# A change to a kernel

A Trainium2 kernel in raw Bass. Each change is traced through the code before it is run; then its result is given, and at the end why.

## The inputs

From the reference program:

~~~python
kernel_name = 'mk_cond_resid_d2_seqx_r8_168db9'
~~~

The reference program's inputs, by name, type and shape:

~~~text
x: float32 [16, 128, 128]
fside_Bx8_0: float32 [16, 8]
condB_sharedgateprob: float32 [16]
itok_B_0_8: int32 [16]
L0_cond_Wg: float32 [8, 128, 512]
L0_cond_Wu: float32 [8, 128, 512]
L0_cond_Wd: float32 [8, 512, 128]
L0_cond_Sg: float32 [128, 512]
L0_cond_Su: float32 [128, 512]
L0_cond_Sd: float32 [512, 128]
L1_cond_W1: float32 [10, 128, 32]
L1_cond_b1: float32 [10, 32]
L1_cond_W2: float32 [10, 32, 128]
L1_cond_b2: float32 [10, 128]
L1_cond_gamma: float32 [10, 128]
L1_cond_beta: float32 [10, 128]
~~~

## The kernel

This version passes the check below. Lines that stand in the diff are not repeated here, as marked.

~~~python
from contextlib import ExitStack
import concourse.bass as bass
from concourse import mybir
P = 128
B, S, D = 16, 128, 128
NE, F = 9, 512
CHUNKS = F // P
TILES = 4
BATCHES = B // TILES
N = BATCHES * S
A = 32
LANGS = 10
LAG = 3
# ... lines 14 to 20 stand in the diff
HIDDEN_RESCALE = H_SCALE / (W_SCALE * X_SCALE)
OUT_RESCALE = 1.0 / (W_SCALE * H_SCALE)
F32 = mybir.dt.float32
F16 = mybir.dt.float16
I32 = mybir.dt.int32
# ... lines 26 to 39 stand in the diff
def build(nc, xT, weights, gates, language, w1, w2b2, b1, affine, out):
    with ExitStack() as ctx:
        def sb(name, shape, dt):
            return ctx.enter_context(nc.sbuf_tensor(name, shape, dt))
        def bank(name):
            return ctx.enter_context(nc.psum_tensor(name, [P, N], F32))
        def sem(name):
            return ctx.enter_context(nc.semaphore(name))
        x_full = sb("x_full", [P, TILES * N], F32)
        x_hi = sb("x_hi", [P, TILES * N], F16)
        x_lo = sb("x_lo", [P, TILES * N], F16)
        gx_hi = sb("gx_hi", [P, GX_SLOTS * N], F16)
        gx_lo = sb("gx_lo", [P, GX_SLOTS * N], F16)
        w_full = sb("w_full", [P, NE * W_COLS], F32)
        w_hi = sb("w_hi", [P, NE * W_COLS], F16)
        w_lo = sb("w_lo", [P, NE * W_COLS], F16)
        warm = sb("warm", [P, F], F16)
        gates_in = sb("gates_in", [P, B * NE], F32)
        rest = sb("rest", [P, B], F32)
        coef = sb("coef", [P, NE * B], F32)
        silu = sb("silu", [P, 2 * N], F32)
        hidden = sb("hidden", [P, 2 * N], F32)
        h_hi = sb("h_hi", [P, CHUNKS * N], F16)
        h_lo = sb("h_lo", [P, CHUNKS * N], F16)
        ident = sb("ident", [P, P], F32)
        ids = sb("ids", [1, B], I32)
        w1_sb = sb("w1_sb", [P, BATCHES * A], F32)
        w2b2_sb = sb("w2b2_sb", [A + 1, BATCHES * D], F32)
        b1_sb = sb("b1_sb", [A, BATCHES], F32)
        affine_sb = sb("affine_sb", [P, B * 2 * D], F32)
        x2T = sb("x2T", [P, N], F32)
        adapt_h = sb("adapt_h", [A + 1, N], F32)
        x2 = sb("x2", [P, N], F32)
        x2_beta = sb("x2_beta", [P, N], F32)
        y = sb("y", [P, N], F32)
        scaled = sb("scaled", [P, N], F32)
        result = sb("result", [P, TILES * N], F32)
        stats = sb("stats", [P, BATCHES * 6], F32)
        mean_sum = sb("mean_sum", [P, BATCHES], F32)
        mean_diff = sb("mean_diff", [P, BATCHES], F32)
        dev_sum = sb("dev_sum", [P, BATCHES], F32)
        between = sb("between", [P, BATCHES], F32)
        mean = sb("mean", [P, BATCHES], F32)
        var_eps = sb("var_eps", [P, BATCHES], F32)
        rstd = sb("rstd", [P, BATCHES], F32)
        minus_half = sb("minus_half", [P, BATCHES], F32)
        gate_ps = [bank("gate_ps0"), bank("gate_ps1")]
        up_ps = [bank("up_ps0"), bank("up_ps1")]
        moe_ps = [bank("moe_ps0"), bank("moe_ps1")]
        adapt_ps = bank("adapt_ps")
# ... lines 90 to 98 stand in the diff
        w0_loaded = [sem(f"w0_loaded{i}") for i in range(3)]
        w_loaded = [sem(f"w_loaded{e}") for e in range(1, NE)]
        adapter_loaded = sem("adapter_loaded")
        affine_loaded = sem("affine_loaded")
        stored = sem("stored")
        warm_ready = sem("warm_ready")
        coef_ready = sem("coef_ready")
        rest_ready = sem("rest_ready")
        x_hi_ready = sem("x_hi_ready")
        x_lo_ready = sem("x_lo_ready")
        x_rest_hi_ready = sem("x_rest_hi_ready")
        x_rest_ready = sem("x_rest_ready")
        w_hi_ready = sem("w_hi_ready")
        w_lo_ready = sem("w_lo_ready")
        gx_hi_ready = sem("gx_hi_ready")
        gx_lo_ready = sem("gx_lo_ready")
        gate_done = sem("gate_done")
        up_done = sem("up_done")
        down_done = sem("down_done")
        silu_ready = sem("silu_ready")
        hidden_ready = sem("hidden_ready")
        h_hi_ready = sem("h_hi_ready")
        h_lo_ready = sem("h_lo_ready")
        ident_zeroed = sem("ident_zeroed")
        consts_ready = sem("consts_ready")
        ones_ready = sem("ones_ready")
        x2T_ready = sem("x2T_ready")
        adapt_done = sem("adapt_done")
        x2_transposed = sem("x2_transposed")
        adapt_h_ready = sem("adapt_h_ready")
        x2_ready = sem("x2_ready")
        back_done = sem("back_done")
        y_ready = sem("y_ready")
        stats_ready = sem("stats_ready")
        halves_ready = sem("halves_ready")
        between_ready = sem("between_ready")
        mean_ready = sem("mean_ready")
        var_eps_ready = sem("var_eps_ready")
        rstd_ready = sem("rstd_ready")
        x2_beta_ready = sem("x2_beta_ready")
        scaled_ready = sem("scaled_ready")
        result_ready = sem("result_ready")
        def cols(tensor, index, width, rows=P):
            return tensor[0:rows, index * width:(index + 1) * width]
        def expert_w(tensor, e, third, f):
# ... lines 144 to 149 stand in the diff
        @block.sync
        def _(sp):
            sp.dma_start(cols(x_full, 0, N), xT[0]).then_inc(x_loaded[0], 16)
            for third in range(2):
                sp.dma_start(cols(w_full, third, F), weights[0, :, third * F:(third + 1) * F]).then_inc(w0_loaded[third], 16)
            sp.dma_start(cols(x_full, 1, N), xT[1]).then_inc(x_loaded[1], 16)
            sp.dma_start(cols(w_full, 2, F), weights[0, :, 2 * F:]).then_inc(w0_loaded[2], 16)
            for e in range(1, NE):
                sp.dma_start(cols(w_full, e, W_COLS), weights[e]).then_inc(w_loaded[e - 1], 16)
                if e in (2, 3):
                    sp.dma_start(cols(x_full, e, N), xT[e]).then_inc(x_loaded[e], 16)
            sp.wait_ge(ids_loaded, 16)
            def load_adapter(t):
                for q in range(BATCHES):
                    lang = sp.value_load(ids[0:1, t * BATCHES + q:t * BATCHES + q + 1], min_val=0, max_val=LANGS - 1)
                    one = bass.ds(lang, 1)
                    sp.dma_start(cols(w1_sb, q, A), w1[one].rearrange("l h a -> (l h) a")).then_inc(adapter_loaded, 16)
                    sp.dma_start(cols(w2b2_sb, q, D, A + 1),
                                 w2b2[one].rearrange("l a h -> (l a) h")).then_inc(adapter_loaded, 16)
                    sp.dma_start(b1_sb[:, q:q + 1], b1[one].rearrange("l a o -> (l a) o")).then_inc(adapter_loaded, 16)
            load_adapter(0)
            for b in range(B):
# ... lines 172 to 251 stand in the diff
            pe.wait_ge(warm_ready, 1)
            for _ in range(WARM_UP):
                nc.tensor.matmul(moe_ps[0][:, :], warm[:, 0:P], warm[:, :], start=True, stop=True)
# ... lines 255 to 294 stand in the diff
            act.dma_start(gates_in[:, :], gates.to_broadcast([P, B * NE])).then_inc(gates_loaded, 16)
            act.dma_start(ids[:, :], language).then_inc(ids_loaded, 16)
            def gated_x_hi(g, q):
                t, e = GROUPS[g]
                batch = t * BATCHES + q
                if t > 0 and e == 0 and q == 0:
                    act.wait_ge(x_loaded[t], 16)
                nc.scalar.activation(gx_part(gx_hi, g, q), cols(x_full, batch, S), ACT.Copy,
                                     scale=coef[:, e * B + batch:e * B + batch + 1]).then_inc(gx_hi_ready, 1)
            def weight_hi(e, third):
                if e == 0:
                    act.wait_ge(w0_loaded[third], 16)
                elif third == 0:
                    act.wait_ge(w_loaded[e - 1], 16)
                nc.scalar.activation(cols(w_hi, 3 * e + third, F), cols(w_full, 3 * e + third, F), ACT.Copy,
                                     scale=W_SCALE).then_inc(w_hi_ready, 1)
            def silu_of(n):
# ... lines 312 to 333 stand in the diff
            act.wait_ge(coef_ready, 1)
            for q in range(BATCHES):
                gated_x_hi(0, q)
            weight_hi(0, 1)
            for n in range(LAST + 1):
                silu_of(n)
                if n == 0:
                    weight_hi(0, 2)
                if n > 0:
                    hidden_hi(n - 1)
                if n in W_AT:
# ... lines 345 to 361 stand in the diff
                t, e = GROUPS[g]
                batch = t * BATCHES + q
                dve.wait_ge(gx_hi_ready, gx_count[g, q])
                nc.vector.scalar_tensor_tensor(out=gx_part(gx_lo, g, q), in0=cols(x_full, batch, S),
                                               scalar=coef[:, e * B + batch:e * B + batch + 1],
                                               in1=gx_part(gx_hi, g, q), op0=ALU.mult,
                                               op1=ALU.subtract).then_inc(gx_lo_ready, 1)
            def weight_lo(e, third):
                dve.wait_ge(w_hi_ready, 3 * e + third + 1)
                nc.vector.scalar_tensor_tensor(out=cols(w_lo, 3 * e + third, F), in0=cols(w_full, 3 * e + third, F),
                                               scalar=W_SCALE, in1=cols(w_hi, 3 * e + third, F), op0=ALU.mult,
                                               op1=ALU.subtract).then_inc(w_lo_ready, 1)
            def hidden_of(n):
                dve.wait_ge(silu_ready, n + 1)
# ... lines 376 to 444 stand in the diff
            nc.vector.tensor_tensor(cols(x_lo, 0, N), cols(x_full, 0, N), cols(x_hi, 0, N),
                                    ALU.subtract).then_inc(x_lo_ready, 1)
            weight_lo(0, 0)
            dve.wait_ge(coef_ready, 1)
            for q in range(BATCHES):
                gated_x_lo(0, q)
# ... lines 451 to 459 stand in the diff
                    hidden_lo(n - 1)
                if n in W_AT:
# ... lines 462 to 485 stand in the diff
            shared_in = gates_in[:, B * (NE - 1):]
            nc.gpsimd.tensor_scalar(rest[:, :], shared_in, -X_SCALE, X_SCALE, ALU.mult,
                                    ALU.add).then_inc(rest_ready, 1)
            nc.gpsimd.tensor_scalar(coef[:, (NE - 1) * B:], shared_in, X_SCALE, None, ALU.mult)
            pool.wait_ge(rest_ready, 1)
            per_expert = coef[:, 0:(NE - 1) * B].rearrange("p (e b) -> p e b", b=B)
            nc.gpsimd.tensor_tensor(per_expert, gates_in[:, 0:B * (NE - 1)].rearrange("p (b e) -> p e b", b=B),
                                    rest[:, :].rearrange("p (o b) -> p o b", o=1).to_broadcast([P, NE - 1, B]),
                                    ALU.mult).then_inc(coef_ready, 1)
            for t in range(1, TILES):
                pool.wait_ge(x_loaded[t], 16)
                nc.gpsimd.tensor_copy(cols(x_hi, t, N), cols(x_full, t, N)).then_inc(x_rest_hi_ready, 1)
                pool.wait_ge(x_rest_hi_ready, t)
                nc.gpsimd.tensor_tensor(cols(x_lo, t, N), cols(x_full, t, N), cols(x_hi, t, N),
                                        ALU.subtract).then_inc(x_rest_ready, 1)
            nc.gpsimd.memset(ident[:, :], 0.0).then_inc(ident_zeroed, 1)
            nc.gpsimd.memset(minus_half[:, :], -0.5).then_inc(ident_zeroed, 1)
            pool.wait_ge(ident_zeroed, 2)
            nc.gpsimd.affine_select(out=ident[:, :], in_=ident[:, :], compare_op=ALU.not_equal, fill=1.0, base=0,
                                    pattern=[[-1, P]], channel_multiplier=1).then_inc(consts_ready, 1)
            affine_v = affine_sb[:, :].rearrange("p (q two h) -> p q two h", two=2, h=D)
# ... lines 507 to 521 stand in the diff
    import concourse.bacc as bacc
    from concourse.bass_utils import run_bass_kernel_spmd
    a = {name: np.asarray(value) for name, value in inputs.items()}
    wg = np.concatenate([a["L0_cond_Wg"], a["L0_cond_Sg"][None]])
    wu = np.concatenate([a["L0_cond_Wu"], a["L0_cond_Su"][None]])
    wd = np.concatenate([a["L0_cond_Wd"], a["L0_cond_Sd"][None]])
    wd = wd.reshape(NE, CHUNKS, P, D).transpose(0, 2, 1, 3).reshape(NE, P, F)
    arrays = {
        "xT": a["x"].reshape(TILES, N, D).transpose(0, 2, 1),
        "weights": np.concatenate([wg, wu, wd], axis=2),
        "gates": np.concatenate([a["fside_Bx8_0"].reshape(1, -1), a["condB_sharedgateprob"].reshape(1, B)], axis=1),
        "language": a["itok_B_0_8"].reshape(1, B),
        "w1": a["L1_cond_W1"],
        "w2b2": np.concatenate([a["L1_cond_W2"], a["L1_cond_b2"][:, None]], axis=1),
        "b1": a["L1_cond_b1"][:, :, None],
        "affine": np.concatenate([a["L1_cond_gamma"], a["L1_cond_beta"]], axis=1),
    }
    nc = bacc.Bacc("TRN2", target_bir_lowering=False, num_devices=1)
    args = []
    for name in list(arrays):
        arrays[name] = np.ascontiguousarray(arrays[name])
        args.append(nc.dram_tensor(name, arrays[name].shape, mybir.dt.from_np(arrays[name].dtype),
                                   kind="ExternalInput").ap())
    out = nc.dram_tensor(_OUT, (TILES, S, BATCHES, D), F32, kind="ExternalOutput").ap()
    build(nc, *args, out)
    done = run_bass_kernel_spmd(nc, [arrays], core_ids=[0])
    return done.results[0][_OUT].transpose(0, 2, 1, 3).reshape(B, S, D)
~~~

## The check

Each version is built for the chip and then run in the instruction-level simulator with its race detector on. The run must end, and the outputs must be finite and agree with the reference within bounds. A version can fail by a data race, a semaphore race, a deadlock, NaN or inf, wrong values, a read of memory that it has not written, or a refusal by the build. The simulator fills memory that was never written with NaN and refuses most reads of bytes that still belong to an earlier tile.

## Change 1, to the kernel above

~~~diff
--- before.py
+++ after.py
@@ -14,7 +14,9 @@
 LN_EPS = 1e-5
 WARM_UP = 9
 W_COLS = 3 * F
-GX_SLOTS = 3
+GX_SLOTS = 4
+HALF = N // 2
+SPLIT = 3
 W_SCALE = 64.0
 X_SCALE = 8.0
 H_SCALE = 32.0
@@ -26,14 +28,24 @@
 ALU = mybir.AluOpType
 ACT = mybir.ActivationFunctionType
 GROUPS = [(t, e) for e in range(NE) for t in (0, 1)] + [(2, e) for e in range(NE)] + [(3, e) for e in range(NE)]
-STEPS = [(t, e, f) for t, e in GROUPS for f in range(CHUNKS)]
+WHOLE = [(t, e, f, 0, N) for t, e in GROUPS[:len(GROUPS) - SPLIT] for f in range(CHUNKS)]
+HALVES = [(TILES - 1, e, f, at, HALF) for at in (0, HALF) for e in range(NE - SPLIT, NE) for f in range(CHUNKS)]
+STEPS = WHOLE + HALVES
 LAST = len(STEPS) - 1
-DOWN_STEP = {t: max(n for n, (u, _, _) in enumerate(STEPS) if u == t) + LAG for t in range(TILES)}
-JOB_AT = [DOWN_STEP[0] + 1, DOWN_STEP[0] + 21, DOWN_STEP[2] + 1]
+def group_of(n):
+    return GROUPS.index(STEPS[n][:2])
+def down_step(t, at):
+    return max(n for n, s in enumerate(STEPS) if s[0] == t and s[3] <= at < s[3] + s[4]) + LAG
+JOBS = [(0, 0, BATCHES, down_step(0, 0) + 1), (1, 0, BATCHES, down_step(0, 0) + 21),
+        (2, 0, BATCHES, down_step(2, 0) + 1), (TILES - 1, 0, BATCHES // 2, down_step(TILES - 1, 0) + 1)]
+TAIL = (TILES - 1, BATCHES // 2, BATCHES // 2)
+BEFORE = [sum(job[2] for job in JOBS[:j]) for j in range(len(JOBS) + 1)]
 GX_AT = {}
 for g in range(2, len(GROUPS)):
     for q in range(BATCHES):
-        GX_AT.setdefault(max(CHUNKS * (g - 1) - 1 + q, 0), []).append((g, q))
+        ahead = g - (len(GROUPS) - SPLIT - 1)
+        at = len(WHOLE) - 10 + 10 * (ahead * BATCHES + q) // 16 if ahead >= 0 else CHUNKS * (g - 1) - 1 + q
+        GX_AT.setdefault(max(at, 0), []).append((g, q))
 GX_AT[1] = [(1, 0), (1, 1)]
 GX_AT[2] = [(1, 2), (1, 3)]
 W_AT = {2 * CHUNKS * e + s: (e + 1, third) for e in range(NE - 1) for third, s in enumerate((2, 4, 6))}
@@ -90,9 +102,9 @@
         x2_ps = bank("x2_ps")
         back_ps = adapt_ps
         last_tile = TILES - 1
-        last_moe_ps = moe_ps[last_tile % 2]
-        tail_in_ps = [adapt_ps, moe_ps[0], x2_ps, last_moe_ps]
-        tail_y_ps = gate_ps + up_ps
+        last_moe_ps = moe_ps[0]
+        tail_in_ps = [adapt_ps, moe_ps[1]]
+        tail_y_ps = [gate_ps[0], up_ps[0]]
         gates_loaded = sem("gates_loaded")
         ids_loaded = sem("ids_loaded")
         x_loaded = [sem(f"x_loaded{t}") for t in range(TILES)]
@@ -144,6 +156,12 @@
             return cols(tensor, (e * 3 + third) * CHUNKS + f, P)
         def gx_part(tensor, g, q):
             return cols(tensor, (g % GX_SLOTS) * BATCHES + q, S)
+        def moe_bank(t, at):
+            return moe_ps[0] if at > 0 else moe_ps[t % 2]
+        def h_slot(tensor, n):
+            return tensor[:, n % CHUNKS * N:n % CHUNKS * N + STEPS[n][4]]
+        def pair_slot(tensor, n):
+            return tensor[:, n % 2 * N:n % 2 * N + STEPS[n][4]]
         gx_order = [(0, q) for q in range(BATCHES)] + [gq for n in sorted(GX_AT) for gq in GX_AT[n]]
         gx_count = {gq: i + 1 for i, gq in enumerate(gx_order)}
         block = ctx.enter_context(nc.Block())
@@ -172,80 +190,89 @@
                 lang = sp.value_load(ids[0:1, b:b + 1], min_val=0, max_val=LANGS - 1)
                 sp.dma_start(cols(affine_sb, b, 2 * D),
                              affine[bass.ds(lang, 1)].to_broadcast([P, 2 * D])).then_inc(affine_loaded, 16)
-            for t in range(TILES - 1):
-                sp.wait_ge(back_done, t + 1)
-                load_adapter(t + 1)
-                sp.wait_ge(result_ready, BATCHES * (t + 1))
-                sp.dma_start(out[t].rearrange("s b h -> s (b h)"), cols(result, t, N)).then_inc(stored, 16)
-            sp.wait_ge(result_ready, BATCHES * last_tile + BATCHES // 2)
-            sp.dma_start(out[last_tile, :, 0:BATCHES // 2].rearrange("s b h -> s (b h)"),
-                         cols(result, 2 * last_tile, N // 2)).then_inc(stored, 16)
-            sp.wait_ge(stored, 16 * (TILES - 1 + 2))
+            for j, (t, first, count, _) in enumerate(JOBS):
+                if t < last_tile:
+                    sp.wait_ge(back_done, j + 1)
+                    load_adapter(t + 1)
+                sp.wait_ge(result_ready, BEFORE[j + 1])
+                sp.dma_start(out[t, :, first:first + count].rearrange("s b h -> s (b h)"),
+                             result[:, t * N + first * S:t * N + (first + count) * S]).then_inc(stored, 16)
+            sp.wait_ge(result_ready, B - 1)
+            sp.dma_start(out[last_tile, :, BATCHES - 2], cols(result, B - 2, S)).then_inc(stored, 16)
+            sp.wait_ge(stored, 16 * (len(JOBS) + 2))
         @block.tensor
         def _(pe):
             def gate(n):
-                t, e, f = STEPS[n]
-                hi, lo, psum = expert_w(w_hi, e, 0, f), expert_w(w_lo, e, 0, f), gate_ps[n % 2][:, :]
+                t, e, f, at, width = STEPS[n]
+                hi, lo, psum = expert_w(w_hi, e, 0, f), expert_w(w_lo, e, 0, f), gate_ps[n % 2][:, 0:width]
+                x_at = slice(t * N + at, t * N + at + width)
                 if f == 0 and t == 0:
                     pe.wait_ge(w_hi_ready, 3 * e + 1)
                 if n > 1:
                     pe.wait_ge(silu_ready, n - 1)
                 if n == 0:
                     pe.wait_ge(x_hi_ready, 1)
-                nc.tensor.matmul(psum, hi, cols(x_hi, t, N), start=True, stop=False)
+                nc.tensor.matmul(psum, hi, x_hi[:, x_at], start=True, stop=False)
                 if n == 0:
                     pe.wait_ge(x_lo_ready, 1)
-                nc.tensor.matmul(psum, hi, cols(x_lo, t, N), start=False, stop=False)
+                nc.tensor.matmul(psum, hi, x_lo[:, x_at], start=False, stop=False)
                 if f == 0 and t == 0:
                     pe.wait_ge(w_lo_ready, 3 * e + 1)
-                nc.tensor.matmul(psum, lo, cols(x_hi, t, N), start=False, stop=True).then_inc(gate_done, 1)
+                nc.tensor.matmul(psum, lo, x_hi[:, x_at], start=False, stop=True).then_inc(gate_done, 1)
             def up(n):
-                t, e, f = STEPS[n]
-                g = n // CHUNKS
-                hi, lo, psum = expert_w(w_hi, e, 1, f), expert_w(w_lo, e, 1, f), up_ps[n % 2][:, :]
+                t, e, f, at, width = STEPS[n]
+                g = group_of(n)
+                hi, lo, psum = expert_w(w_hi, e, 1, f), expert_w(w_lo, e, 1, f), up_ps[n % 2][:, 0:width]
+                gx_at = slice(g % GX_SLOTS * N + at, g % GX_SLOTS * N + at + width)
                 if f == 0 and t == 0:
                     pe.wait_ge(w_hi_ready, 3 * e + 2)
                 if f == 0:
                     pe.wait_ge(gx_hi_ready, gx_count[g, BATCHES - 1])
                 if n > 1:
                     pe.wait_ge(hidden_ready, n - 1)
-                nc.tensor.matmul(psum, hi, cols(gx_hi, g % GX_SLOTS, N), start=True, stop=False)
+                nc.tensor.matmul(psum, hi, gx_hi[:, gx_at], start=True, stop=False)
                 if f == 0:
                     pe.wait_ge(gx_lo_ready, gx_count[g, BATCHES - 1])
-                nc.tensor.matmul(psum, hi, cols(gx_lo, g % GX_SLOTS, N), start=False, stop=False)
+                nc.tensor.matmul(psum, hi, gx_lo[:, gx_at], start=False, stop=False)
                 if f == 0 and t == 0:
                     pe.wait_ge(w_lo_ready, 3 * e + 2)
-                nc.tensor.matmul(psum, lo, cols(gx_hi, g % GX_SLOTS, N), start=False, stop=True).then_inc(up_done, 1)
+                nc.tensor.matmul(psum, lo, gx_hi[:, gx_at], start=False, stop=True).then_inc(up_done, 1)
             def down(n):
-                t, e, f = STEPS[n]
-                hi, lo, psum = expert_w(w_hi, e, 2, f), expert_w(w_lo, e, 2, f), moe_ps[t % 2][:, :]
+                t, e, f, at, width = STEPS[n]
+                hi, lo, psum = expert_w(w_hi, e, 2, f), expert_w(w_lo, e, 2, f), moe_bank(t, at)[:, at:at + width]
+                hi_slot, lo_slot = h_slot(h_hi, n), h_slot(h_lo, n)
                 if f == 0 and t == 0:
                     pe.wait_ge(w_lo_ready, 3 * e + 3)
                 if f == 0 and e == 0 and t > 1:
                     pe.wait_ge(x2T_ready, t - 1)
-                start, stop = e == 0 and f == 0, e == NE - 1 and f == CHUNKS - 1
+                if f == 0 and at > 0:
+                    pe.wait_ge(x2T_ready, 3)
+                start = f == 0 and e == (NE - SPLIT if at > 0 else 0)
+                stop = e == NE - 1 and f == CHUNKS - 1
                 pe.wait_ge(h_hi_ready, n + 1)
-                nc.tensor.matmul(psum, hi, cols(h_hi, f, N), start=start, stop=False)
-                nc.tensor.matmul(psum, lo, cols(h_hi, f, N), start=False, stop=False)
+                nc.tensor.matmul(psum, hi, hi_slot, start=start, stop=False)
+                nc.tensor.matmul(psum, lo, hi_slot, start=False, stop=False)
                 pe.wait_ge(h_lo_ready, n + 1)
-                nc.tensor.matmul(psum, hi, cols(h_lo, f, N), start=False, stop=stop).then_inc(down_done, 1)
-            def adapter_in(t):
-                pe.wait_ge(x2T_ready, t + 1)
+                nc.tensor.matmul(psum, hi, lo_slot, start=False, stop=stop).then_inc(down_done, 1)
+            def adapter_in(j):
+                t, first, count, _ = JOBS[j]
+                pe.wait_ge(x2T_ready, j + 1)
                 pe.wait_ge(adapter_loaded, 16 * 3 * BATCHES * (t + 1))
-                if t > 0:
-                    pe.wait_ge(y_ready, BATCHES * t)
-                    pe.wait_ge(x2_ready, t)
-                for q in range(BATCHES):
+                if j > 0:
+                    pe.wait_ge(y_ready, BEFORE[j])
+                    pe.wait_ge(x2_ready, j)
+                for q in range(first, first + count):
                     last = nc.tensor.matmul(cols(adapt_ps, q, S, A), cols(w1_sb, q, A), cols(x2T, q, S),
                                             start=True, stop=True)
                 last.then_inc(adapt_done, 1)
                 pe.wait_ge(consts_ready, 1)
-                for q in range(BATCHES):
+                for q in range(first, first + count):
                     last = nc.tensor.transpose(cols(x2_ps, q, S), cols(x2T, q, S), ident[:, :])
                 last.then_inc(x2_transposed, 1)
-            def adapter_back(t):
-                pe.wait_ge(adapt_h_ready, BATCHES * (t + 1))
-                for q in range(BATCHES):
+            def adapter_back(j):
+                _, first, count, _ = JOBS[j]
+                pe.wait_ge(adapt_h_ready, BEFORE[j + 1])
+                for q in range(first, first + count):
                     last = nc.tensor.matmul(cols(back_ps, q, S), cols(adapt_h, q, S, A + 1),
                                             cols(w2b2_sb, q, D, A + 1), start=True, stop=True)
                 last.then_inc(back_done, 1)
@@ -255,40 +282,34 @@
             gate(0)
             gate(1)
             for n in range(LAST + 1):
-                t, e, f = STEPS[n]
-                if f == 0 and n < 2 * CHUNKS * NE and t == 1 and e == 0 or f == 0 and n >= 2 * CHUNKS * NE and e == 0:
+                t, e, f, _, _ = STEPS[n]
+                if t > 0 and e == 0 and f == 0:
                     pe.wait_ge(x_rest_ready, t)
                 if n > 1:
                     gate(n)
                 up(n)
                 if n >= LAG:
                     down(n - LAG)
-                for job, at in enumerate(JOB_AT):
+                for j, (_, _, _, at) in enumerate(JOBS):
                     if n == at + 1:
-                        adapter_in(job)
+                        adapter_in(j)
                     if n == at + 4:
-                        adapter_back(job)
+                        adapter_back(j)
             for n in range(LAST + 1 - LAG, LAST + 1):
                 down(n)
-            pe.wait_ge(adapter_loaded, 16 * 3 * BATCHES * TILES)
-            for q in range(BATCHES):
-                pe.wait_ge(x2T_ready, last_tile + q + 1)
-                nc.tensor.matmul(tail_in_ps[q][0:A, 0:S], cols(w1_sb, q, A), cols(x2T, q, S),
+            _, first, count = TAIL
+            pe.wait_ge(y_ready, BEFORE[-1])
+            for i, q in enumerate(range(first, first + count)):
+                pe.wait_ge(x2T_ready, len(JOBS) + i + 1)
+                nc.tensor.matmul(tail_in_ps[i][0:A, 0:S], cols(w1_sb, q, A), cols(x2T, q, S),
                                  start=True, stop=True).then_inc(adapt_done, 1)
-            for q in range(BATCHES):
-                nc.tensor.matmul(tail_y_ps[q][:, 0:D], cols(x2T, q, S), ident[:, :], start=True, stop=False,
+                nc.tensor.transpose(cols(x2_ps, q, S), cols(x2T, q, S), ident[:, :]).then_inc(x2_transposed, 1)
+            for i, q in enumerate(range(first, first + count)):
+                nc.tensor.matmul(tail_y_ps[i][:, 0:D], cols(x2T, q, S), ident[:, :], start=True, stop=False,
                                  is_transpose=True)
-                pe.wait_ge(adapt_h_ready, BATCHES * last_tile + q + 1)
-                nc.tensor.matmul(tail_y_ps[q][:, 0:D], cols(adapt_h, q, S, A + 1), cols(w2b2_sb, q, D, A + 1),
+                pe.wait_ge(adapt_h_ready, BEFORE[-1] + i + 1)
+                nc.tensor.matmul(tail_y_ps[i][:, 0:D], cols(adapt_h, q, S, A + 1), cols(w2b2_sb, q, D, A + 1),
                                  start=False, stop=True).then_inc(back_done, 1)
-            pe.wait_ge(affine_loaded, 16 * B)
-            for q in range(BATCHES):
-                beta = slice((last_tile * BATCHES + q) * 2 * D + D, (last_tile * BATCHES + q + 1) * 2 * D)
-                nc.tensor.matmul(cols(x2_ps, q, S), cols(x2T, q, S), ident[:, :], start=True, stop=False,
-                                 is_transpose=True)
-                last = nc.tensor.matmul(cols(x2_ps, q, S), adapt_h[A:A + 1, q * S:(q + 1) * S],
-                                        affine_sb[A:A + 1, beta], start=False, stop=True)
-            last.then_inc(x2_transposed, 1)
         @block.scalar
         def _(act):
             nc.scalar.preload_act_table(ACT.Silu)
@@ -312,22 +333,24 @@
                 act.wait_ge(gate_done, n + 1)
                 if n > 1:
                     act.wait_ge(hidden_ready, n - 1)
-                nc.scalar.activation(cols(silu, n % 2, N), gate_ps[n % 2][:, :], ACT.Silu,
+                nc.scalar.activation(pair_slot(silu, n), gate_ps[n % 2][:, 0:STEPS[n][4]], ACT.Silu,
                                      scale=1.0 / W_SCALE).then_inc(silu_ready, 1)
             def hidden_hi(n):
                 act.wait_ge(hidden_ready, n + 1)
-                nc.scalar.activation(cols(h_hi, n % CHUNKS, N), cols(hidden, n % 2, N), ACT.Copy).then_inc(h_hi_ready, 1)
-            def adapter_relu(t):
-                act.wait_ge(adapt_done, t + 1)
+                nc.scalar.activation(h_slot(h_hi, n), pair_slot(hidden, n), ACT.Copy).then_inc(h_hi_ready, 1)
+            def adapter_relu(j):
+                t, first, count, _ = JOBS[j]
+                act.wait_ge(adapt_done, j + 1)
                 act.wait_ge(adapter_loaded, 16 * 3 * BATCHES * (t + 1))
-                for q in range(BATCHES):
+                for q in range(first, first + count):
                     nc.scalar.activation(cols(adapt_h, q, S, A), cols(adapt_ps, q, S, A), ACT.Relu,
                                          bias=b1_sb[:, q:q + 1]).then_inc(adapt_h_ready, 1)
-                act.wait_ge(x2_transposed, t + 1)
-                if t > 0:
-                    act.wait_ge(x2_beta_ready, t)
-                    act.wait_ge(y_ready, BATCHES * t)
-                nc.scalar.activation(x2[:, :], x2_ps[:, :], ACT.Copy).then_inc(x2_ready, 1)
+                act.wait_ge(x2_transposed, j + 1)
+                if j > 0:
+                    act.wait_ge(x2_beta_ready, j)
+                    act.wait_ge(y_ready, BEFORE[j])
+                part = slice(first * S, (first + count) * S)
+                nc.scalar.activation(x2[:, part], x2_ps[:, part], ACT.Copy).then_inc(x2_ready, 1)
             act.wait_ge(x_loaded[0], 16)
             nc.scalar.activation(cols(x_hi, 0, N), cols(x_full, 0, N), ACT.Copy).then_inc(x_hi_ready, 1)
             weight_hi(0, 0)
@@ -345,17 +368,17 @@
                     weight_hi(*W_AT[n])
                 for g, q in GX_AT.get(n, ()):
                     gated_x_hi(g, q)
-                for job, at in enumerate(JOB_AT):
+                for j, (_, _, _, at) in enumerate(JOBS):
                     if n == at + 2:
-                        adapter_relu(job)
+                        adapter_relu(j)
             hidden_hi(LAST)
-            for q in range(BATCHES):
-                act.wait_ge(adapt_done, last_tile + q + 1)
-                nc.scalar.activation(cols(adapt_h, q, S, A), tail_in_ps[q][0:A, 0:S], ACT.Relu,
+            _, first, count = TAIL
+            for i, q in enumerate(range(first, first + count)):
+                act.wait_ge(adapt_done, len(JOBS) + i + 1)
+                nc.scalar.activation(cols(adapt_h, q, S, A), tail_in_ps[i][0:A, 0:S], ACT.Relu,
                                      bias=b1_sb[:, q:q + 1]).then_inc(adapt_h_ready, 1)
-            act.wait_ge(result_ready, BATCHES * TILES)
-            act.dma_start(out[last_tile, :, BATCHES // 2:].rearrange("s b h -> s (b h)"),
-                          cols(result, 2 * TILES - 1, N // 2)).then_inc(stored, 16)
+            act.wait_ge(result_ready, B)
+            act.dma_start(out[last_tile, :, BATCHES - 1], cols(result, B - 1, S)).then_inc(stored, 16)
         @block.vector
         def _(dve):
             def gated_x_lo(g, q):
@@ -376,69 +399,73 @@
                 if n > 1:
                     dve.wait_ge(h_lo_ready, n - 1)
                 dve.wait_ge(up_done, n + 1)
-                nc.vector.scalar_tensor_tensor(out=cols(hidden, n % 2, N), in0=cols(silu, n % 2, N),
-                                               scalar=HIDDEN_RESCALE, in1=up_ps[n % 2][:, :], op0=ALU.mult,
+                nc.vector.scalar_tensor_tensor(out=pair_slot(hidden, n), in0=pair_slot(silu, n),
+                                               scalar=HIDDEN_RESCALE, in1=up_ps[n % 2][:, 0:STEPS[n][4]], op0=ALU.mult,
                                                op1=ALU.mult).then_inc(hidden_ready, 1)
             def hidden_lo(n):
                 dve.wait_ge(h_hi_ready, n + 1)
-                nc.vector.tensor_tensor(cols(h_lo, n % CHUNKS, N), cols(hidden, n % 2, N), cols(h_hi, n % CHUNKS, N),
-                                        ALU.subtract).then_inc(h_lo_ready, 1)
-            def moe_out(t):
-                dve.wait_ge(down_done, DOWN_STEP[t] - LAG + 1)
-                if t > 0:
-                    dve.wait_ge(x2_transposed, t)
+                nc.vector.tensor_tensor(h_slot(h_lo, n), pair_slot(hidden, n), h_slot(h_hi, n), ALU.subtract).then_inc(h_lo_ready, 1)
+            def moe_out(j):
+                t, first, count, _ = JOBS[j]
+                dve.wait_ge(down_done, down_step(t, first * S) - LAG + 1)
+                if j > 0:
+                    dve.wait_ge(x2_transposed, j)
                 nc.vector.scalar_tensor_tensor(out=x2T[:, :], in0=moe_ps[t % 2][:, :], scalar=OUT_RESCALE,
                                                in1=cols(x_full, t, N), op0=ALU.mult,
                                                op1=ALU.add).then_inc(x2T_ready, 1)
-            def norm_stats(t, q):
-                done = t * BATCHES + q + 1
-                if q == 0:
-                    dve.wait_ge(back_done, t + 1)
-                    dve.wait_ge(x2_ready, t + 1)
+            def norm_stats(j, i):
+                q = JOBS[j][1] + i
+                if i == 0:
+                    dve.wait_ge(back_done, j + 1)
+                    dve.wait_ge(x2_ready, j + 1)
                 nc.vector.tensor_tensor(cols(y, q, D), cols(back_ps, q, D), cols(x2, q, D),
                                         ALU.add).then_inc(y_ready, 1)
-                dve.wait_ge(y_ready, done)
+                dve.wait_ge(y_ready, BEFORE[j] + i + 1)
                 nc.vector.bn_stats(cols(stats, q, 6), cols(y, q, D)).then_inc(stats_ready, 1)
-            def norm_moments(t):
+            def norm_moments(j, first, count):
+                part = slice(first, first + count)
                 half = stats[:, :].rearrange("p (q s) -> p q s", s=6)
-                mean_even, dev_even, mean_odd, dev_odd = half[:, :, 1], half[:, :, 2], half[:, :, 4], half[:, :, 5]
-                dve.wait_ge(stats_ready, BATCHES * (t + 1))
-                nc.vector.tensor_tensor(mean_sum[:, :], mean_even, mean_odd, ALU.add).then_inc(halves_ready, 1)
-                nc.vector.tensor_tensor(mean_diff[:, :], mean_even, mean_odd, ALU.subtract).then_inc(halves_ready, 1)
-                nc.vector.scalar_tensor_tensor(out=dev_sum[:, :], in0=dev_even, scalar=D * LN_EPS, in1=dev_odd,
+                mean_even, dev_even = half[:, part, 1], half[:, part, 2]
+                mean_odd, dev_odd = half[:, part, 4], half[:, part, 5]
+                dve.wait_ge(stats_ready, BEFORE[j] + count)
+                nc.vector.tensor_tensor(mean_sum[:, part], mean_even, mean_odd, ALU.add).then_inc(halves_ready, 1)
+                nc.vector.tensor_tensor(mean_diff[:, part], mean_even, mean_odd, ALU.subtract).then_inc(halves_ready, 1)
+                nc.vector.scalar_tensor_tensor(out=dev_sum[:, part], in0=dev_even, scalar=D * LN_EPS, in1=dev_odd,
                                                op0=ALU.add, op1=ALU.add).then_inc(halves_ready, 1)
-                dve.wait_ge(halves_ready, 3 * (t + 1))
-                nc.vector.tensor_scalar(mean[:, :], mean_sum[:, :], 0.5, None, ALU.mult).then_inc(mean_ready, 1)
-                nc.vector.scalar_tensor_tensor(out=between[:, :], in0=mean_diff[:, :], scalar=0.25,
-                                               in1=mean_diff[:, :], op0=ALU.mult,
+                dve.wait_ge(halves_ready, 3 * (j + 1))
+                nc.vector.tensor_scalar(mean[:, part], mean_sum[:, part], 0.5, None, ALU.mult).then_inc(mean_ready, 1)
+                nc.vector.scalar_tensor_tensor(out=between[:, part], in0=mean_diff[:, part], scalar=0.25,
+                                               in1=mean_diff[:, part], op0=ALU.mult,
                                                op1=ALU.mult).then_inc(between_ready, 1)
-                dve.wait_ge(between_ready, t + 1)
-                nc.vector.scalar_tensor_tensor(out=var_eps[:, :], in0=dev_sum[:, :], scalar=1.0 / D,
-                                               in1=between[:, :], op0=ALU.mult,
+                dve.wait_ge(between_ready, j + 1)
+                nc.vector.scalar_tensor_tensor(out=var_eps[:, part], in0=dev_sum[:, part], scalar=1.0 / D,
+                                               in1=between[:, part], op0=ALU.mult,
                                                op1=ALU.add).then_inc(var_eps_ready, 1)
             def norm_scaled(t, q, y_q):
                 gamma = cols(affine_sb, 2 * (t * BATCHES + q), D)
                 nc.vector.scalar_tensor_tensor(out=cols(scaled, q, D), in0=y_q, scalar=mean[:, q:q + 1], in1=gamma,
                                                op0=ALU.subtract, op1=ALU.mult).then_inc(scaled_ready, 1)
-            def norm_result(t, q, x2_beta_q):
-                dve.wait_ge(rstd_ready, t + 1)
-                dve.wait_ge(scaled_ready, t * BATCHES + q + 1)
+            def norm_result(j, t, q, done):
+                dve.wait_ge(rstd_ready, j + 1)
+                dve.wait_ge(scaled_ready, done)
                 nc.vector.scalar_tensor_tensor(out=cols(result, t * BATCHES + q, D), in0=cols(scaled, q, D),
-                                               scalar=rstd[:, q:q + 1], in1=x2_beta_q,
+                                               scalar=rstd[:, q:q + 1], in1=cols(x2_beta, q, D),
                                                op0=ALU.mult, op1=ALU.add).then_inc(result_ready, 1)
-            def norm_out(t, q):
+            def norm_out(j, i):
+                t, first, _, _ = JOBS[j]
                 dve.wait_ge(affine_loaded, 16 * B)
-                dve.wait_ge(mean_ready, t + 1)
-                norm_scaled(t, q, cols(y, q, D))
-                dve.wait_ge(x2_beta_ready, t + 1)
-                norm_result(t, q, cols(x2_beta, q, D))
-            def job_part(t, at):
-                if 5 <= at < 9:
-                    norm_stats(t, at - 5)
-                if at == 9:
-                    norm_moments(t)
-                if 11 <= at < 15:
-                    norm_out(t, at - 11)
+                dve.wait_ge(mean_ready, j + 1)
+                norm_scaled(t, first + i, cols(y, first + i, D))
+                dve.wait_ge(x2_beta_ready, j + 1)
+                norm_result(j, t, first + i, BEFORE[j] + i + 1)
+            def job_part(j, since):
+                _, first, count, _ = JOBS[j]
+                if 0 <= since - 5 < count:
+                    norm_stats(j, since - 5)
+                if since == 5 + count:
+                    norm_moments(j, first, count)
+                if 0 <= since - 7 - count < count:
+                    norm_out(j, since - 7 - count)
             nc.vector.memset(warm[:, :], 0.0).then_inc(warm_ready, 1)
             nc.vector.memset(adapt_h[A:A + 1, :], 1.0).then_inc(ones_ready, 1)
             dve.wait_ge(x_hi_ready, 1)
@@ -451,9 +478,9 @@
             weight_lo(0, 1)
             for n in range(LAST + 1):
                 hidden_of(n)
-                for job, at in enumerate(JOB_AT):
+                for j, (_, _, _, at) in enumerate(JOBS):
                     if n == at:
-                        moe_out(job)
+                        moe_out(j)
                 if n == 0:
                     weight_lo(0, 2)
                 if n > 0:
@@ -462,24 +489,31 @@
                     weight_lo(*W_AT[n])
                 for g, q in GX_AT.get(n, ()):
                     gated_x_lo(g, q)
-                for job, at in enumerate(JOB_AT):
-                    job_part(job, n - at)
+                for j, (_, _, _, at) in enumerate(JOBS):
+                    job_part(j, n - at)
             hidden_lo(LAST)
+            t, first, count = TAIL
+            j = len(JOBS)
             dve.wait_ge(down_done, LAST + 1)
-            for q in range(BATCHES):
+            dve.wait_ge(x2T_ready, j)
+            for q in range(first, first + count):
                 nc.vector.scalar_tensor_tensor(out=cols(x2T, q, S), in0=cols(last_moe_ps, q, S), scalar=OUT_RESCALE,
-                                               in1=cols(x_full, last_tile * BATCHES + q, S), op0=ALU.mult,
+                                               in1=cols(x2T, q, S), op0=ALU.mult,
                                                op1=ALU.add).then_inc(x2T_ready, 1)
-            for q in range(BATCHES):
-                dve.wait_ge(back_done, last_tile + q + 1)
-                nc.vector.bn_stats(cols(stats, q, 6), tail_y_ps[q][:, 0:D]).then_inc(stats_ready, 1)
-            norm_moments(last_tile)
-            dve.wait_ge(mean_ready, TILES)
-            for q in range(BATCHES):
-                norm_scaled(last_tile, q, tail_y_ps[q][:, 0:D])
-            dve.wait_ge(x2_transposed, TILES)
-            for q in range(BATCHES):
-                norm_result(last_tile, q, cols(x2_ps, q, D))
+            for i, q in enumerate(range(first, first + count)):
+                dve.wait_ge(x2_transposed, j + i + 1)
+                nc.vector.tensor_tensor(cols(x2_beta, q, D), cols(x2_ps, q, D),
+                                        cols(affine_sb, 2 * (t * BATCHES + q) + 1, D), ALU.add).then_inc(x2_beta_ready, 1)
+            for i, q in enumerate(range(first, first + count)):
+                dve.wait_ge(back_done, j + i + 1)
+                nc.vector.bn_stats(cols(stats, q, 6), tail_y_ps[i][:, 0:D]).then_inc(stats_ready, 1)
+            norm_moments(j, first, count)
+            dve.wait_ge(mean_ready, j + 1)
+            for i, q in enumerate(range(first, first + count)):
+                norm_scaled(t, q, tail_y_ps[i][:, 0:D])
+            dve.wait_ge(x2_beta_ready, j + count)
+            for i, q in enumerate(range(first, first + count)):
+                norm_result(j, t, q, BEFORE[j] + i + 1)
         @block.gpsimd
         def _(pool):
             pool.wait_ge(gates_loaded, 16)
@@ -507,15 +541,18 @@
             x2_v = x2[:, :].rearrange("p (q h) -> p q h", h=D)
             x2_beta_v = x2_beta[:, :].rearrange("p (q h) -> p q h", h=D)
             pool.wait_ge(affine_loaded, 16 * B)
-            for t in range(TILES):
-                if t < last_tile:
-                    pool.wait_ge(x2_ready, t + 1)
-                    if t > 0:
-                        pool.wait_ge(result_ready, BATCHES * t)
-                    beta = affine_v[:, t * BATCHES:(t + 1) * BATCHES, 1]
-                    nc.gpsimd.tensor_tensor(x2_beta_v, x2_v, beta, ALU.add).then_inc(x2_beta_ready, 1)
-                pool.wait_ge(var_eps_ready, t + 1)
-                nc.gpsimd.tensor_tensor(rstd[:, :], var_eps[:, :], minus_half[:, :], ALU.pow).then_inc(rstd_ready, 1)
+            for j, (t, first, count) in enumerate([job[:3] for job in JOBS] + [TAIL]):
+                if j < len(JOBS):
+                    part = slice(first, first + count)
+                    pool.wait_ge(x2_ready, j + 1)
+                    if j > 0:
+                        pool.wait_ge(result_ready, BEFORE[j])
+                    beta = affine_v[:, t * BATCHES + first:t * BATCHES + first + count, 1]
+                    nc.gpsimd.tensor_tensor(x2_beta_v[:, part], x2_v[:, part], beta, ALU.add).then_inc(x2_beta_ready, 1)
+                part = slice(first, first + count)
+                pool.wait_ge(var_eps_ready, j + 1)
+                nc.gpsimd.tensor_tensor(rstd[:, part], var_eps[:, part], minus_half[:, part],
+                                        ALU.pow).then_inc(rstd_ready, 1)
 _OUT = "out_dram"
 def kernel(**inputs):
     import numpy as np
~~~

### Trace

1. Hunks in order.
   - Constants: `GX_SLOTS` 3→4 (`gx_hi`, `gx_lo` grow 1 KiB each per partition); `HALF`, `SPLIT` added.
   - Schedule: `STEPS = WHOLE + HALVES`, `JOBS`, `TAIL`, `BEFORE`, new `GX_AT` places for the last groups.
   - PSUM roles: `last_moe_ps = moe_ps[0]`, two `tail_in_ps`, two `tail_y_ps`.
   - Helpers `moe_bank`, `h_slot`, `pair_slot`.
   - SP: stores per job, `result_ready` thresholds, `stored`.
   - PE: `gate`, `up`, `down` take column ranges; adapter jobs are indexed by `j`; the tail covers two batches.
   - ACT: narrowed silu, hidden and relu; tail of two batches; final store of one batch.
   - DVE: `moe_out`, norm functions and `job_part` by job; new tail reading `x2T` and `x2_ps`.
   - Pool: five passes for `rstd`, the first four also for `x2_beta`.

2. Schedule numbers. `GROUPS` has 18+9+9 = 36 entries. `WHOLE` has 33·4 = 132 steps, n = 0..131. `HALVES` has 2·3·4 = 24 steps: at=0 is n = 132..143, at=256 is n = 144..155. `LAST` = 155. `down_step(0,0)` = 67+3 = 70, `down_step(2,0)` = 107+3 = 110, `down_step(3,0)` = 143+3 = 146. The job places are 71, 91, 111 and 147. `BEFORE` = [0,4,8,12,14].

3. Gated-x slots. Groups 32..35 are placed at n = 122..131, with slots 0..3. Is a slot overwritten while PE still reads it? Group 32 enters slot 0 at n=122, over group 28, whose last `up` is n=115. Group 35 enters slot 3 from n=129, over group 31, whose last `up` is n=127. ACT has waited `gate_done` n+1 in `silu_of(n)`, and `gate(n)` follows `up(n-1)` on PE. The Trainium skill's TensorE page says matmuls complete in program order, so the old reads are finished. On DVE, `hidden_of(n)` waits `up_done`. `gx_order` follows the same sorted issue order, so counts agree: at n=122 it is (31,3), (32,0), (32,1). Closed.

4. Hidden slots and widths. 132 % 4 = 0, so `n % CHUNKS` still equals f, and a half step uses the first 256 columns of its slot, written and read through the same helper. The waits `hidden_ready n-1`, `h_lo_ready n-1` and `silu_ready n-1` are unchanged. Closed.

5. Accumulation banks. For t=3, n = 108..131 fill all of `moe_ps[1]`, started at e=0, f=0. n = 132..143 add into columns 0:256. Columns 256:512 hold experts 0..5 only, with no `stop`. `moe_out(3)` reads the whole bank after `down_done` ≥ 144, so `x2T` columns 256:512 become x plus that partial sum. n = 144..155 start afresh in `moe_ps[0][:,256:512]` after `pe.wait_ge(x2T_ready, 3)`, which follows the tile-2 read of that bank. The DVE tail adds `last_moe_ps` to `x2T`, so the sum is complete. The PSUM page says `last_mm` has no observable effect on hardware and that hardware allows a synchronised partial read. The arithmetic closes.

6. Job 3 on PE and ACT. `moe_out(3)` is at n=147, `adapter_in` at 148, `adapter_relu` at 149, `adapter_back` at 151. All are within 155. `y_ready` thresholds use `BEFORE[3]` = 12, supplied by the three earlier jobs. `x2T` is rewritten only after `x2_transposed` ≥ 3. Closed.

7. Job 3 on DVE. Do all parts of `job_part(3, n - 147)` fall inside the loop? With count = 2:
   - `0 <= since - 5 < count`: since 5, 6, so n = 152, 153; `y_ready` and `stats_ready` reach 14.
   - `since == 5 + count`: since 7, n = 154; `halves_ready` 12, `var_eps_ready` 4.
   - `0 <= since - 7 - count < count`: since 9, 10, so n = 156, 157.

   The loop is `for n in range(LAST + 1)`, ending at n = 155, where since is 8. After it comes `hidden_lo(LAST)` and then the tail directly. So `norm_out(3, 0)` and `norm_out(3, 1)` are never emitted. Jobs 0..2 with count 4 need since 11..14: the latest is 111+14 = 125, inside the loop.

8. Consequences for counters. `scaled_ready` gets 12 from jobs 0..2 and 2 from the tail's `norm_scaled`: 14 in all. The tail calls `norm_result(j, t, q, BEFORE[j] + i + 1)` with j=4, so `dve.wait_ge(scaled_ready, done)` asks for 15 and then 16. Are the other tail waits met before it?
   - `stats_ready` ≥ 14+2 = 16: 14+2, met.
   - `halves_ready` ≥ 15: 12+3, met.
   - `x2_beta_ready` ≥ 6: four from Pool, two from DVE. Pool's fourth needs `x2_ready` 4 and `result_ready` 12, met.
   - `rstd_ready` ≥ 5: Pool's passes need `var_eps_ready` 4 and 5, both given, met.

   DVE therefore stops at `scaled_ready` ≥ 15 with 14, and no other instruction increments it.

9. Downstream. `result_ready` stays at 12. SP waits for `BEFORE[4]` = 14 on its fourth store and ACT waits for `B` = 16. Neither can be met, so the run cannot end.

10. Tail on PE. `pe.wait_ge(y_ready, BEFORE[-1])` asks for 14, given at n=153. `adapt_ps` is free then, because both `norm_stats(3)` reads have finished; `moe_ps[1]` is free after `moe_out(3)`. `gate_ps[0]` and `up_ps[0]` were last read at step 154, which the `down_done` chain behind `x2T_ready` covers. Adapter weights: `adapter_loaded` was waited at 192 in `adapter_in(3)`. Closed.

11. `x2_ps` in the tail. PE transposes q=2 and raises `x2_transposed` to 5, then transposes q=3 and raises it to 6. DVE's `wait_ge(x2_transposed, j + i + 1)` lets it read q=2 at 5. Does something keep PE's q=3 write away from that read? PE's second trip waits only `x2T_ready` ≥ 6, which DVE gave before its read. Both are in one 2 KiB bank and the same quadrants, with disjoint columns. The PSUM page says such an overlap raises `PSUM_COLLISION` on hardware even with disjoint columns. PE has the tail-in matmul before that transpose, so whether they overlap depends on timing. This stays open as a possible bank conflict, met shortly before the stop of step 8.

12. New operands on Pool and DVE. Pool touches only SBUF. DVE's `x2_beta` add has one PSUM and one SBUF input, both fp32, and `affine_loaded` was waited in earlier jobs. The `part` slices of `[P, 4]` tensors step along the row and all start at partition 0. Legal.

13. Weighing. The missing `norm_out` calls follow from fixed Python ranges, and the unmet wait `scaled_ready` ≥ 15 against 14 holds on every schedule. The `x2_ps` overlap is earlier but depends on timing and on how strictly disjoint columns of a bank are judged. The forecast is a hang: DVE on `scaled_ready`, with SP and ACT on `result_ready`; a bank conflict is the second choice.

Verdict before the run: it deadlocks (chance of passing: 2 in 100).

### Result

The version failed with a data race.

~~~text
PsumBankConflict: PSUM bank conflict (core 0): DVE READ(x2_ps) and the earlier PE WRITE(x2_ps) both use PSUM bank 7, partitions 0-31, and nothing orders them: the earlier instruction is PE instruction #1459 and engine DVE is only synchronized with PE instructions through #1457.
Prior Instruction I-2929 :  PE Matmult out=[dt.float32@x2_ps_set+384:[[512, 128], [1, 128]]] in=[dt.float32@ident_set:[[128, 128], [1, 128]], dt.float32@x2T_set+384:[[512, 128], [1, 128]]] start_tensor_calc=True stop_tensor_calc=True is_transpose=True tile_size=(128, 128) tile_position=(0, 0)  update:S[x2_transposed]++1
Current Instruction I-5418 : DVE TensorTensor wait:S[x2_transposed]>=5 out=[dt.float32@x2_beta_set+256:[[512, 128], [1, 128]]] in=[dt.float32@x2_ps_set+256:[[512, 128], [1, 128]], dt.float32@affine_sb_set+3712:[[4096, 128], [1, 128]]] op=AluOpType.add  update:S[x2_beta_ready]++1
~~~

## Trying a fix

Step 11 found this: PE #1459 writes batch 3 at `x2_ps_set+384` while DVE I-5418 reads batch 2 at +256 in bank 7; `x2_transposed` ≥ 5 covers only #1457. Steps 7 and 8 name the hang behind it, mended too: the `norm_out(3, ...)` calls never emitted.

~~~diff
--- before.py
+++ after.py
@@ -501,6 +501,8 @@
                                                in1=cols(x2T, q, S), op0=ALU.mult,
                                                op1=ALU.add).then_inc(x2T_ready, 1)
-            for i, q in enumerate(range(first, first + count)):
-                dve.wait_ge(x2_transposed, j + i + 1)
+            for i in range(JOBS[-1][2]):
+                norm_out(j - 1, i)
+            dve.wait_ge(x2_transposed, j + count)
+            for i, q in enumerate(range(first, first + count)):
                 nc.vector.tensor_tensor(cols(x2_beta, q, D), cols(x2_ps, q, D),
                                         cols(affine_sb, 2 * (t * BATCHES + q) + 1, D), ALU.add).then_inc(x2_beta_ready, 1)
~~~

DVE now waits for `x2_transposed` 6, after PE's last `x2_ps` write. The two `norm_out` calls bring `scaled_ready` and `result_ready` to 14, so the tail reaches 16. They stand before DVE's own `x2_beta_ready` increments, so their wait for 4 counts Pool's alone. Pool's fourth pass needs nothing from the tail, so no cycle arises. The remaining risk is a hidden fault in tail code that has not yet run. Chance of passing: 88 in 100.

The patched version passed the check.

The run confirms the two edits together: the race is gone and the run ends. That the added `norm_out` calls were needed for it to end rests on the counts of steps 7 and 8; neither edit was tested alone, nor was the patched version run on a chip. Waiting for `j + count` cures the race. It gives up the overlap of DVE's first `x2_beta` add with PE's second trip, and job 3's `norm_out` calls now stand in the tail. A second bank for q=3, in both the transpose and the add, would also have removed the conflict, though not the hang. All eight banks are allocated, so it would have to be one that is free in the tail, such as `gate_ps[1]`.

## Why change 1 failed

The deciding rule comes from the Trainium skill's PSUM page, and the check enforces it: a PE write and a DVE read must be ordered per bank and quadrant, and disjoint columns do not help.

Before the change, the tail raised `x2_transposed` once, by `last.then_inc(x2_transposed, 1)` after all its `x2_ps` writes, and DVE waited for that before its first read of them. A chip would be exposed too: the page reports `PSUM_COLLISION` and mostly wrong read data when such accesses overlap.

For the second fault, a wait can be met only by increments that the Python loops emit.

The trace in hindsight. Step 13 went wrong. Step 11 had found the exact pair, bank and missing order, but left it "open as a possible bank conflict" whose overlap "depends on timing". Step 13 then ranked the certain hang above it.

Step 13 assumed without support that disjoint columns might be judged leniently, although the page that step 11 cited says they still collide. The check names data races, which turn on missing order rather than actual overlap, so the report did not depend on timing; only an actual overlap on a chip does. The conflict is also earlier in DVE program order than the `scaled_ready` wait.

The second fault, in steps 7 to 9, recounts correctly, but the failing run stopped before it. Step 10 has one wrong number: `adapter_in(3)` has t = 3 and waits for `adapter_loaded` ≥ 16·3·4·4 = 768, while 192 is tile 0's count. Its conclusion that the weights are loaded still holds.

To carry over. When a tail is split so that a reader starts after the first of several PE writes, check whether the remaining writes share the reader's PSUM bank and quadrants. An unordered pair there is a race even at disjoint columns, and it can show before a later deadlock on that engine.
